# Semaphore waits of all five engines written as direct wait_ge calls with explicit first-image guards, and the x prefetch schedule restated in closed form

A Trainium2 kernel in raw Bass, reviewed for correctness before it was run.

## The reference

~~~python
import numpy as np
import jax
import jax.numpy as jnp
def _softmax(x, axis=-1):
    return jax.nn.softmax(x, axis=axis)
def _gelu(x):
    return jax.nn.gelu(x, approximate=True)
def _silu(x):
    return jax.nn.silu(x)
def _sigmoid(x):
    return jax.nn.sigmoid(x)
def _layernorm(x, axis=-1, eps=1e-5):
    m = jnp.mean(x, axis=axis, keepdims=True)
    v = jnp.var(x, axis=axis, keepdims=True)
    return (x - m) / jnp.sqrt(v + eps)
def _scatter_add(tgt, idx, src, axis=0):
    return tgt.at[idx].add(src)
def _segment_sum(src, seg, n):
    return jax.ops.segment_sum(src, seg, n)
kernel_name = 'mk_conv_seq_d1_conv_nhwc768_752565'
def setup_inputs(seed: int = 0):
    np.random.seed(seed)
    _w = jnp.asarray
    def _rec_inputs():
        import jax
        import jax.numpy as jnp
        _gk = jax.random.key(seed)
        x = -4.65e-05 + 0.9999 * jax.random.normal(jax.random.fold_in(_gk, 1), (16, 64, 64, 768), jnp.float32)
        return x
    x = _rec_inputs()
    def _L0_conv_setup():
        import jax, jax.numpy as jnp
        import numpy as np
        RATE = 0.25
        def _low_mask(w, h):
            line = int((w * h * RATE) ** 0.5 // 2)
            m = np.zeros((w, h), dtype=np.float32)
            m[w // 2 - line:w // 2 + line, h // 2 - line:h // 2 + line] = 1.0
            return jnp.asarray(m)
        def fft_low(x):
            xb = jnp.transpose(x, (0, 3, 2, 1))
            w, h = (xb.shape[-2], xb.shape[-1])
            mask = _low_mask(w, h)
            fft = jnp.fft.fftshift(jnp.fft.fft2(xb, norm='forward'), axes=(-2, -1))
            fft = fft * mask
            inv = jnp.fft.ifft2(jnp.fft.ifftshift(fft, axes=(-2, -1)), norm='forward').real
            inv = jnp.abs(inv)
            return jnp.transpose(inv, (0, 3, 2, 1))
        key = jax.random.key(seed)
        k_x, k_w1, k_b1, k_w2, k_b2 = jax.random.split(key, 5)
        B, H, W, C = (16, 64, 64, 768)
        Dh = int(C * 0.25)
        s1 = 1.0 / np.sqrt(C)
        s2 = 1.0 / np.sqrt(Dh)
        return {'x': jax.random.normal(k_x, (B, H, W, C), dtype=jnp.float32), 'W1': jax.random.uniform(k_w1, (Dh, C), jnp.float32, -s1, s1), 'b1': jax.random.uniform(k_b1, (Dh,), jnp.float32, -s1, s1), 'W2': jax.random.uniform(k_w2, (C, Dh), jnp.float32, -s2, s2), 'b2': jax.random.uniform(k_b2, (C,), jnp.float32, -s2, s2)}
    _L0_conv_all = _L0_conv_setup()
    _L0_conv_in = {k: v for k, v in _L0_conv_all.items() if k in ('W1', 'b1', 'W2', 'b2', )}
    del _L0_conv_all
    return {
        "x": x,
        "L0_conv_W1": _L0_conv_in["W1"],
        "L0_conv_b1": _L0_conv_in["b1"],
        "L0_conv_W2": _L0_conv_in["W2"],
        "L0_conv_b2": _L0_conv_in["b2"],
    }
def reference(x, L0_conv_W1, L0_conv_b1, L0_conv_W2, L0_conv_b2):
    import jax
    import jax.numpy as jnp
    def _L0_conv_ref(x, W1, b1, W2, b2):
        import jax, jax.numpy as jnp
        import numpy as np
        RATE = 0.25
        def _low_mask(w, h):
            line = int((w * h * RATE) ** 0.5 // 2)
            m = np.zeros((w, h), dtype=np.float32)
            m[w // 2 - line:w // 2 + line, h // 2 - line:h // 2 + line] = 1.0
            return jnp.asarray(m)
        def fft_low(x):
            xb = jnp.transpose(x, (0, 3, 2, 1))
            w, h = (xb.shape[-2], xb.shape[-1])
            mask = _low_mask(w, h)
            fft = jnp.fft.fftshift(jnp.fft.fft2(xb, norm='forward'), axes=(-2, -1))
            fft = fft * mask
            inv = jnp.fft.ifft2(jnp.fft.ifftshift(fft, axes=(-2, -1)), norm='forward').real
            inv = jnp.abs(inv)
            return jnp.transpose(inv, (0, 3, 2, 1))
        xs = jnp.einsum('bhwc,dc->bhwd', x, W1) + b1
        xs = jax.nn.gelu(xs, approximate=False)
        xs = fft_low(xs)
        xs = jnp.einsum('bhwd,cd->bhwc', xs, W2) + b2
        return x + xs
    def _gn(v, G=32, eps=1e-5):
        B_, H_, W_, C_ = v.shape
        g = v.reshape(B_, H_, W_, G, C_ // G)
        m = jnp.mean(g, axis=(1, 2, 4), keepdims=True)
        s = jnp.var(g, axis=(1, 2, 4), keepdims=True)
        return ((g - m) / jnp.sqrt(s + eps)).reshape(v.shape)
    def _ln_c(v, eps=1e-6):
        m = jnp.mean(v, axis=-1, keepdims=True)
        s = jnp.var(v, axis=-1, keepdims=True)
        return (v - m) / jnp.sqrt(s + eps)
    def _ln_t(v, eps=1e-5):
        m = jnp.mean(v, axis=-1, keepdims=True)
        s = jnp.var(v, axis=-1, keepdims=True)
        return (v - m) / jnp.sqrt(s + eps)
    def _to_tokens(v):
        B_, H_, W_, C_ = v.shape
        return v.reshape(B_, H_ * W_, C_)
    def _from_tokens(t, like):
        return t.reshape(like.shape)
    x = _L0_conv_ref(x, L0_conv_W1, L0_conv_b1, L0_conv_W2, L0_conv_b2)
    return x
_drawn_inputs = setup_inputs
def setup_inputs(seed=0):
    import zlib
    import numpy as np
    out = dict(_drawn_inputs(seed))
    spreads = {}
    factors = {'L0_conv_b1': 8.0}
    for name, (base, spread) in spreads.items():
        noise = np.random.default_rng([zlib.crc32(name.encode()), seed]).standard_normal(out[name].shape)
        drawn = base * np.exp(spread * noise) if base else spread * noise
        out[name] = jnp.asarray(drawn.astype(out[name].dtype))
    for name, factor in factors.items():
        out[name] = (out[name] * factor).astype(out[name].dtype)
    return out
~~~

## The kernel before

This version passed the check below.

~~~python
from contextlib import ExitStack
import concourse.bass as bass
from concourse import mybir
F32 = mybir.dt.float32
F32R = mybir.dt.float32r
ALU = mybir.AluOpType
ACT = mybir.ActivationFunctionType
P = 128
IMAGES, H, W, C, D = 16, 64, 64, 768, 192
KC = C // P
TILES = H * W // P
PAIRS = TILES // 2
GROUP = 4
GROUPS = TILES // GROUP
DB = D - P
HALF = C // 2
BLOCKS = 4
UNITS = TILES * KC // BLOCKS
UPP = UNITS // PAIRS
XT_SLOTS = 4
AHEAD = 2
LAG = 6
HALVES = 2 * TILES
CHUNK = 8
CHUNKS = W // 2 // CHUNK
COLS_LOADS = 16 * 6
YBANKS = 3
def lowpass_kernel(nc, x, w1t, b1, w2t, b2, identity, filter_w, filter_h, corner_in, corner_out, out):
    x_v = x.rearrange("b h w c -> b (h w) c").rearrange("b (t p) c -> b p t c", p=P)
    out_v = out.rearrange("b h w c -> b (h w) c").rearrange("b (t p) c -> b p t c", p=P)
    rows = nc.dram_tensor("filtered_rows", (H, W, D), F32, kind="Internal").ap()
    rows_in = rows.rearrange("(t a) w d -> (a w) t d", a=2)
    ctx = ExitStack()
    with ctx:
        def sb(name, shape, dt=F32):
            return ctx.enter_context(nc.sbuf_tensor(name, shape, dt))
        def sem(name):
            return ctx.enter_context(nc.semaphore(name))
        xs = sb("xs", [P, TILES, C])
        w1s = sb("w1s", [P, KC, 2 * D], F32R)
        w2a_hi = sb("w2a_hi", [P, C], F32R)
        w2a_lo = sb("w2a_lo", [P, C], F32R)
        w2b_hi = sb("w2b_hi", [P, C], F32R)
        w2b_lo = sb("w2b_lo", [P, C], F32R)
        ident = sb("ident", [P, P])
        b1_rows = sb("b1_rows", [P, D])
        fw_hi = sb("fw_hi", [P, P], F32R)
        fw_lo = sb("fw_lo", [P, P], F32R)
        fh = sb("fh", [P, P])
        corner_w = sb("corner_w", [P, 4])
        corner_hw = sb("corner_hw", [P, 4 * P], F32R)
        xt_hi = sb("xt_hi", [P, XT_SLOTS, BLOCKS * P], F32R)
        xt_lo = sb("xt_lo", [P, XT_SLOTS, BLOCKS * P], F32R)
        hid = sb("hid", [P, 2, 2, D])
        hid_hi = sb("hid_hi", [P, 2, 2, D], F32R)
        hid_lo = sb("hid_lo", [P, 2, 2, D], F32R)
        filt = sb("filt", [P, 2, 2, D])
        cols_a = sb("cols_a", [P, 2, CHUNK, P])
        cols_b = sb("cols_b", [P, 2, 4, 2 * DB])
        diff = sb("diff", [P, D])
        corner_acc = sb("corner_acc", [P, D])
        corner = sb("corner", [P, 2 * P], F32R)
        ya_hi = sb("ya_hi", [P, TILES, P], F32R)
        ya_lo = sb("ya_lo", [P, TILES, P], F32R)
        yb = sb("yb", [P, TILES, P], F32R)
        y_abs = sb("y_abs", [P, 2, 4 * P])
        yb1 = sb("yb1", [P, 2, GROUP, P], F32R)
        ps = [ctx.enter_context(nc.psum_tensor(f"ps{n}", [P, 512], F32)) for n in range(8)]
        ps_xt = ps[0:2]
        ps_h = ps[2:4]
        ps_f = ps[4]
        ps_o = ps[5:8]
        ps_corner = ps[3]
        ps_y = [ps[0:3], ps[5:8]]
        s_const = sem("const_loaded")
        s_setup = sem("setup_done")
        s_chain = sem("setup_chain")
        s_x = [sem(f"x_loaded{g}") for g in range(GROUPS)]
        s_t = sem("transposed")
        s_xhi = sem("xt_hi_ready")
        s_xlo = sem("xt_lo_ready")
        s_m1 = sem("mm1_unit_done")
        s_sum = sem("hid_summed")
        s_pre = sem("hid_pre_ready")
        s_gelu = sem("gelu_done")
        s_hlo = sem("hid_lo_ready")
        s_f = sem("filtered_w")
        s_fs = sem("filtered_staged")
        s_fw = [sem(f"rows_written{n}") for n in range(2)]
        s_cols = [sem(f"cols_loaded{n}") for n in range(2)]
        s_diff = sem("corner_diff")
        s_acc = sem("corner_acc_done")
        s_cmm = sem("corner_sums_done")
        s_chi = sem("corner_hi_ready")
        s_corner = sem("corner_ready")
        s_y = sem("y_bank_done")
        s_yhi = sem("y_hi_ready")
        s_ylo = sem("y_lo_ready")
        s_yb1 = sem("yb1_ready")
        s_o = sem("out_half_done")
        s_add = sem("out_half_added")
        s_out = [sem(f"stored{g}") for g in range(GROUPS)]
        block = ctx.enter_context(nc.Block())
        def y_columns(y, c, v):
            return y[:].rearrange("p t (a n) -> p (t a) n", a=4)[:, :, CHUNK * c + 4 * v:CHUNK * c + 4 * v + 4]
        def wait(eng, s, per_image, i, n):
            if isinstance(i, int):
                if per_image * i + n > 0:
                    eng.wait_ge(s, per_image * i + n)
            else:
                eng.wait_ge(s, i * per_image + n)
        def steps(a, c):
            if a and c:
                return [(s - LAG if s >= LAG else None, s if s < PAIRS else None) for s in range(PAIRS + LAG)]
            return [(s if a else None, s if c else None) for s in range(PAIRS)]
        def turns(eng, turn):
            turn(0, True, False)
            with eng.Fori(1, IMAGES) as i:
                turn(i, True, True)
            turn(IMAGES, False, True)
        def unit_ahead(q, j):
            n = UPP * q + j + AHEAD
            return n if n < UNITS else None
        OUT_HALVES = [(0, 1), (2,), (3,)]
        @block.sync
        def _(sp):
            stage = xs[:, TILES - GROUP, :]
            sp.dma_start(xs[:, TILES - 2:TILES, :].rearrange("p t (k d) -> p (t k) d", d=D)[:, 0:KC, :],
                         w1t.rearrange("(k p) d -> p k d", p=P)).then_inc(s_const, 16)
            sp.dma_start(stage, w2t[0:P, :]).then_inc(s_const, 16)
            for r in range(2):
                sp.dma_start(xs[r * DB:(r + 1) * DB, TILES - GROUP + 1, :], w2t[P:D, :]).then_inc(s_const, 16)
            for r in (64, 96):
                sp.dma_start(xs[r:r + 1, TILES - GROUP - 1, :], b2.rearrange("(a c) -> a c", a=1)).then_inc(s_const, 16)
            sp.dma_start(b1_rows[:], b1.partition_broadcast(P)).then_inc(s_const, 16)
            sp.dma_start(ident[:], identity).then_inc(s_const, 16)
            sp.dma_start(xs[:, TILES - GROUP - 2, 0:P], filter_w).then_inc(s_const, 16)
            sp.dma_start(fh[:], filter_h).then_inc(s_const, 16)
            sp.dma_start(corner_w[:], corner_in).then_inc(s_const, 16)
            sp.dma_start(xs[:, TILES - GROUP - 2, P:5 * P], corner_out).then_inc(s_const, 16)
            def load_x(i, g):
                wait(sp, s_out[g], 16, i, 0)
                sp.dma_start(xs[:, GROUP * g:GROUP * (g + 1), :], x_v[i, :, GROUP * g:GROUP * (g + 1), :]).then_inc(s_x[g], 16)
            def store(i, g):
                wait(sp, s_add, HALVES, i, 2 * GROUP * (g + 1))
                sp.dma_start(out_v[i, :, GROUP * g:GROUP * (g + 1), :], xs[:, GROUP * g:GROUP * (g + 1), :]).then_inc(s_out[g], 16)
            def write_rows(i, q):
                wait(sp, s_fs, PAIRS, i, q + 1)
                sp.dma_start(rows_in[:, 2 * q:2 * q + 2, :], filt[:, q % 2, :, :]).then_inc(s_fw[q % 2], 16)
            def read_cols(i, c):
                if c == 0:
                    for n in range(2):
                        wait(sp, s_fw[n], 16 * PAIRS // 2, i, PAIRS // 2 * 16)
                wait(sp, s_y, YBANKS * CHUNKS, i, YBANKS * (c - 1))
                for w2 in range(2):
                    wc = w2 * W // 2 + CHUNK * c
                    hs = slice(w2 * H, (w2 + 1) * H)
                    sp.dma_start(cols_a[hs, c % 2, :, :], rows[:, wc:wc + CHUNK, 0:P]).then_inc(s_cols[c % 2], 16)
                    for v in range(2):
                        sp.dma_start(cols_b[hs, c % 2, :, v * DB:(v + 1) * DB],
                                     rows[:, wc + 4 * v:wc + 4 * v + 4, P:D]).then_inc(s_cols[c % 2], 16)
            def turn(i, a, c):
                if not c:
                    for g in range(GROUPS):
                        if g == GROUPS - 2:
                            sp.wait_ge(s_setup, 1)
                        load_x(i, g)
                pending = []
                for s, (q, r) in enumerate(steps(a, c)):
                    if r is not None and r % 2 == 1:
                        store(i - 1, r // 2)
                        pending.append((s + 1, r // 2))
                    if q is not None and q >= 1:
                        write_rows(i, q - 1)
                    if a and c and pending and pending[0][0] <= s:
                        load_x(i, pending.pop(0)[1])
                if a:
                    for _, g in pending if c else []:
                        load_x(i, g)
                    write_rows(i, PAIRS - 1)
                    for n in range(CHUNKS):
                        read_cols(i, n)
            turns(sp, turn)
            for g in range(GROUPS):
                sp.wait_ge(s_out[g], 16 * IMAGES)
            for n in range(2):
                sp.wait_ge(s_fw[n], 16 * PAIRS // 2 * IMAGES)
        @block.tensor
        def _(pe):
            pe.wait_ge(s_setup, 1)
            def transpose_unit(i, n):
                if n * BLOCKS % (GROUP * KC) == 0:
                    wait(pe, s_x[n * BLOCKS // (GROUP * KC)], 16, i, 16)
                if n >= 2:
                    wait(pe, s_xlo, UNITS, i, n - 1)
                elif n == 0:
                    wait(pe, s_ylo, YBANKS * CHUNKS, i, 0)
                for b in range(BLOCKS):
                    t, k = divmod(BLOCKS * n + b, KC)
                    ins = nc.tensor.transpose(ps_xt[n % 2][:, b * P:(b + 1) * P], xs[:, t, k * P:(k + 1) * P], ident[:])
                ins.then_inc(s_t, 1)
            def mm1_unit(i, n):
                wait(pe, s_xlo, UNITS, i, n + 1)
                for b in range(BLOCKS):
                    t, k = divmod(BLOCKS * n + b, KC)
                    if k == 0:
                        wait(pe, s_pre, TILES, i, t - 1)
                    hi = xt_hi[:, n % XT_SLOTS, b * P:(b + 1) * P]
                    lo = xt_lo[:, n % XT_SLOTS, b * P:(b + 1) * P]
                    nc.tensor.matmul(ps_h[t % 2][:, 0:2 * D], hi, w1s[:, k, :], start=k == 0, stop=False)
                    ins = nc.tensor.matmul(ps_h[t % 2][:, D:2 * D], lo, w1s[:, k, 0:D], start=False, stop=k == KC - 1)
                ins.then_inc(s_m1, 1)
            def filter_w_pair(i, q):
                wait(pe, s_hlo, PAIRS, i, q + 1)
                wait(pe, s_fs, PAIRS, i, q)
                hi, lo = (m[:, q % 2, :, :].rearrange("p t d -> p (t d)") for m in (hid_hi, hid_lo))
                nc.tensor.matmul(ps_f[:, 0:2 * D], fw_hi[:], hi, start=True, stop=False)
                nc.tensor.matmul(ps_f[:, 0:2 * D], fw_lo[:], hi, start=False, stop=False)
                nc.tensor.matmul(ps_f[:, 0:2 * D], fw_hi[:], lo, start=False, stop=True).then_inc(s_f, 1)
            def corner_sums(i):
                wait(pe, s_acc, PAIRS, i, PAIRS)
                wait(pe, s_pre, TILES, i, TILES)
                nc.tensor.matmul(ps_corner[0:4, 0:D], corner_w[:], corner_acc[:], start=True, stop=True).then_inc(s_cmm, 1)
            def filter_h_chunk(i, c):
                banks = ps_y[c % 2]
                wait(pe, s_cols[c % 2], COLS_LOADS * CHUNKS // 2, i, COLS_LOADS * (c // 2 + 1))
                if c == 0:
                    wait(pe, s_corner, 1, i, 1)
                    wait(pe, s_xlo, UNITS, i, UNITS)
                elif c == 1:
                    wait(pe, s_add, HALVES, i, 0)
                else:
                    wait(pe, s_yhi, YBANKS * CHUNKS, i, YBANKS * (c - 1))
                for v in range(2):
                    nc.tensor.matmul(banks[v][:], corner[:, 0:P], corner_hw[:], start=True, stop=False)
                    for m in range(4):
                        ins = nc.tensor.matmul(banks[v][:, m * P:(m + 1) * P], cols_a[:, c % 2, 4 * v + m, :], fh[:],
                                               start=False, stop=m == 3)
                    ins.then_inc(s_y, 1)
                nc.tensor.matmul(banks[2][:], corner[:, P:2 * P], corner_hw[:], start=True, stop=False)
                for m in range(4):
                    ins = nc.tensor.matmul(banks[2][:, m * P:(m + 1) * P], cols_b[:, c % 2, m, :], fh[:],
                                           start=False, stop=m == 3)
                ins.then_inc(s_y, 1)
            def out_half(i, u):
                t, f = divmod(u, 2)
                if u == 0:
                    wait(pe, s_ylo, YBANKS * CHUNKS, i, YBANKS * CHUNKS)
                if u >= 3:
                    wait(pe, s_add, HALVES, i, u - 2)
                o = ps_o[u % 3][:, 0:HALF]
                n = slice(f * HALF, (f + 1) * HALF)
                nc.tensor.matmul(o, ya_hi[:, t, :], w2a_hi[:, n], start=True, stop=False)
                nc.tensor.matmul(o, ya_hi[:, t, :], w2a_lo[:, n], start=False, stop=False)
                nc.tensor.matmul(o, ya_lo[:, t, :], w2a_hi[:, n], start=False, stop=False)
                nc.tensor.matmul(o, yb[:, t, :], w2b_hi[:, n], start=False, stop=False)
                if u % (2 * GROUP) == 0:
                    wait(pe, s_yb1, GROUPS, i, t // GROUP + 1)
                nc.tensor.matmul(o, yb1[:, t // GROUP % 2, t % GROUP, :], w2b_lo[:, n], start=False, stop=True).then_inc(s_o, 1)
            def turn(i, a, c):
                for q, r in steps(a, c):
                    for j in range(UPP):
                        if q is not None:
                            if q == 0 and j == 0:
                                for n in range(AHEAD):
                                    transpose_unit(i, n)
                            if unit_ahead(q, j) is not None:
                                transpose_unit(i, unit_ahead(q, j))
                            mm1_unit(i, UPP * q + j)
                            if j == 1 and q >= 1:
                                filter_w_pair(i, q - 1)
                        if r is not None:
                            for u in OUT_HALVES[j]:
                                out_half(i - 1, 4 * r + u)
                if a:
                    filter_w_pair(i, PAIRS - 1)
                    corner_sums(i)
                    for n in range(CHUNKS):
                        filter_h_chunk(i, n)
            turns(pe, turn)
        @block.scalar
        def _(act):
            def xt_hi_unit(i, n):
                wait(act, s_t, UNITS, i, n + 1)
                wait(act, s_m1, UNITS, i, n - XT_SLOTS + 1)
                nc.scalar.activation(xt_hi[:, n % XT_SLOTS, :], ps_xt[n % 2][:], ACT.Copy).then_inc(s_xhi, 1)
            def gelu_pair(i, q):
                wait(act, s_pre, TILES, i, 2 * q + 2)
                wait(act, s_f, PAIRS, i, q - 1)
                pre = hid[:, q % 2, :, :]
                nc.scalar.activation(hid_hi[:, q % 2, :, :], pre, ACT.Gelu)
                nc.scalar.activation(pre, pre, ACT.Gelu).then_inc(s_gelu, 1)
            def stage_filtered(i, q):
                wait(act, s_f, PAIRS, i, q + 1)
                wait(act, s_fw[q % 2], 16 * PAIRS // 2, i, 16 * (q // 2))
                nc.scalar.activation(filt[:, q % 2, :, :].rearrange("p t d -> p (t d)"), ps_f[:, 0:2 * D], ACT.Copy).then_inc(s_fs, 1)
            def y_hi_bank(i, c, v):
                wait(act, s_y, YBANKS * CHUNKS, i, YBANKS * c + v + 1)
                bank = ps_y[c % 2][v][:].rearrange("p (m n) -> p n m", m=4)
                n = YBANKS * c + v
                wait(act, s_ylo, YBANKS * CHUNKS, i, n - 1)
                nc.scalar.activation(y_abs[:, n % 2, :], ps_y[c % 2][v][:], ACT.Abs)
                if v < 2:
                    nc.scalar.activation(y_columns(ya_hi, c, v), bank, ACT.Abs).then_inc(s_yhi, 1)
                else:
                    nc.scalar.activation(y_columns(yb, c, 0)[0:DB], bank[0:DB], ACT.Abs)
                    nc.scalar.activation(y_columns(yb, c, 1)[DB:P], bank[DB:P], ACT.Abs).then_inc(s_yhi, 1)
            def yb1_group(i, g):
                if g == 0:
                    wait(act, s_yhi, YBANKS * CHUNKS, i, YBANKS * CHUNKS)
                    wait(act, s_ylo, YBANKS * CHUNKS, i, YBANKS * CHUNKS)
                if g >= 2:
                    wait(act, s_o, HALVES, i, 2 * GROUP * (g - 1))
                src = yb[:, GROUP * g:GROUP * (g + 1), :].rearrange("p t (a c v m) -> p (t a) c v m", a=4, v=2, m=4)
                dst = yb1[:, g % 2, :, :].rearrange("p t (a c v m) -> p (t a) c v m", a=4, v=2, m=4)
                nc.scalar.activation(dst[0:DB, :, :, 0, :], src[0:DB, :, :, 0, :].bitcast(F32), ACT.Copy)
                nc.scalar.activation(dst[0:DB, :, :, 1, :], src[DB:P, :, :, 1, :].bitcast(F32), ACT.Copy).then_inc(s_yb1, 1)
            def turn(i, a, c):
                if c:
                    yb1_group(i - 1, 0)
                for q, r in steps(a, c):
                    for j in range(UPP):
                        if q is not None:
                            if q == 0 and j == 0:
                                for n in range(AHEAD):
                                    xt_hi_unit(i, n)
                            if unit_ahead(q, j) is not None:
                                xt_hi_unit(i, unit_ahead(q, j))
                            if q >= 1 and j == 0:
                                gelu_pair(i, q - 1)
                            if q >= 1 and j == 2:
                                stage_filtered(i, q - 1)
                        if r is not None and r % 2 == 0 and j == 1 and r // 2 + 1 < GROUPS:
                            yb1_group(i - 1, r // 2 + 1)
                if a:
                    gelu_pair(i, PAIRS - 1)
                    stage_filtered(i, PAIRS - 1)
                    for n in range(CHUNKS):
                        for v in range(YBANKS):
                            y_hi_bank(i, n, v)
            turns(act, turn)
        @block.vector
        def _(dve):
            chain = [0]
            def link(ins):
                chain[0] += 1
                ins.then_inc(s_chain, 1)
                dve.wait_ge(s_chain, chain[0])
            dve.wait_ge(s_const, 16 * 12)
            w1f = xs[:, TILES - 2:TILES, :].rearrange("p t (k d) -> p (t k) d", d=D)[:, 0:KC, :]
            w2af, w2bf, b2f = (xs[:, TILES - GROUP + n, :] for n in (0, 1, -1))
            fwf = xs[:, TILES - GROUP - 2, 0:P]
            nc.vector.memset(corner[:].bitcast(F32), 0.0)
            nc.vector.memset(w2b_lo[DB:P, :].bitcast(F32), 0.0)
            nc.vector.memset(yb1[DB:P, :, :, :].bitcast(F32), 1.0)
            nc.vector.tensor_copy(w1s[:, :, 0:D], w1f)
            nc.vector.tensor_copy(w2a_hi[:], w2af)
            nc.vector.tensor_copy(w2b_hi[:], w2bf)
            nc.vector.tensor_copy(corner_hw[:], xs[:, TILES - GROUP - 2, P:5 * P])
            link(nc.vector.tensor_copy(fw_hi[:], fwf))
            nc.vector.tensor_tensor(w1s[:, :, D:2 * D], w1f, w1s[:, :, 0:D].bitcast(F32), ALU.subtract)
            nc.vector.tensor_tensor(w2a_lo[:], w2af, w2a_hi[:].bitcast(F32), ALU.subtract)
            nc.vector.tensor_tensor(w2b_lo[0:DB, :], w2bf[0:DB], w2b_hi[0:DB, :].bitcast(F32), ALU.subtract)
            nc.vector.tensor_tensor(fw_lo[:], fwf, fw_hi[:].bitcast(F32), ALU.subtract)
            nc.vector.tensor_copy(w2b_lo[DB:DB + 1, :], b2f[DB:DB + 1])
            link(nc.vector.tensor_copy(w2b_lo[96:97, :], b2f[96:97]))
            nc.vector.tensor_tensor(w2b_lo[96:97, :], b2f[96:97], w2b_lo[96:97, :].bitcast(F32), ALU.subtract).then_inc(s_setup, 1)
            def xt_lo_unit(i, n):
                wait(dve, s_xhi, UNITS, i, n + 1)
                nc.vector.tensor_tensor(xt_lo[:, n % XT_SLOTS, :], ps_xt[n % 2][:], xt_hi[:, n % XT_SLOTS, :].bitcast(F32),
                                        ALU.subtract).then_inc(s_xlo, 1)
            def hid_sum(i, t):
                wait(dve, s_m1, UNITS, i, -(-KC * (t + 1) // BLOCKS))
                if t % 2 == 0:
                    wait(dve, s_acc, PAIRS, i, t // 2 - 1)
                nc.vector.tensor_tensor(hid[:, t // 2 % 2, t % 2, :], ps_h[t % 2][:, D:2 * D], b1_rows[:], ALU.add).then_inc(s_sum, 1)
            def hid_pre(i, t):
                wait(dve, s_sum, TILES, i, t + 1)
                h = hid[:, t // 2 % 2, t % 2, :]
                nc.vector.tensor_tensor(h, ps_h[t % 2][:, 0:D], h, ALU.add).then_inc(s_pre, 1)
            def hid_lo_pair(i, q):
                wait(dve, s_gelu, PAIRS, i, q + 1)
                wait(dve, s_f, PAIRS, i, q - 1)
                nc.vector.tensor_tensor(hid_lo[:, q % 2, :, :], hid[:, q % 2, :, :], hid_hi[:, q % 2, :, :].bitcast(F32),
                                        ALU.subtract).then_inc(s_hlo, 1)
            def corner_split(i):
                wait(dve, s_cmm, 1, i, 1)
                nc.vector.tensor_copy(corner[0:4, 0:D], ps_corner[0:4, 0:D])
                nc.vector.tensor_copy(corner[0:4, D:2 * P], ps_corner[0:4, P:D]).then_inc(s_chi, 1)
                wait(dve, s_chi, 1, i, 1)
                nc.vector.tensor_tensor(corner[32:36, 0:D], ps_corner[0:4, 0:D], corner[0:4, 0:D].bitcast(F32), ALU.subtract)
                nc.vector.tensor_tensor(corner[32:36, D:2 * P], ps_corner[0:4, P:D], corner[0:4, D:2 * P].bitcast(F32),
                                        ALU.subtract).then_inc(s_corner, 1)
            def y_lo_bank(i, c, v):
                wait(dve, s_yhi, YBANKS * CHUNKS, i, YBANKS * c + v + 1)
                bank = y_abs[:, (YBANKS * c + v) % 2, :].rearrange("p (m n) -> p n m", m=4)
                def lo(dst, src, hi):
                    return nc.vector.tensor_tensor(dst, src, hi.bitcast(F32), ALU.subtract)
                if v < 2:
                    lo(y_columns(ya_lo, c, v), bank, y_columns(ya_hi, c, v)).then_inc(s_ylo, 1)
                else:
                    lo(y_columns(yb, c, 0)[DB:P], bank[0:DB], y_columns(yb, c, 0)[0:DB])
                    lo(y_columns(yb, c, 1)[0:DB], bank[DB:P], y_columns(yb, c, 1)[DB:P]).then_inc(s_ylo, 1)
            def add_half(i, u):
                wait(dve, s_o, HALVES, i, u + 1)
                t, f = divmod(u, 2)
                x_half = xs[:, t, f * HALF:(f + 1) * HALF]
                nc.vector.tensor_tensor(x_half, ps_o[u % 3][:, 0:HALF], x_half, ALU.add).then_inc(s_add, 1)
            def turn(i, a, c):
                for q, r in steps(a, c):
                    for j in range(UPP):
                        if q is not None:
                            if q == 0 and j == 0:
                                for n in range(AHEAD):
                                    xt_lo_unit(i, n)
                            if unit_ahead(q, j) is not None:
                                xt_lo_unit(i, unit_ahead(q, j))
                            if q >= 1 and j == 0:
                                hid_lo_pair(i, q - 1)
                            if j >= 1:
                                hid_sum(i, 2 * q + j - 1)
                                hid_pre(i, 2 * q + j - 1)
                        if r is not None:
                            for u in OUT_HALVES[j]:
                                add_half(i - 1, 4 * r + u)
                if a:
                    hid_lo_pair(i, PAIRS - 1)
                    corner_split(i)
                    for n in range(CHUNKS):
                        for v in range(YBANKS):
                            y_lo_bank(i, n, v)
            turns(dve, turn)
        @block.gpsimd
        def _(pool):
            def turn(i, a, c):
                if not a:
                    return
                for q in range(PAIRS):
                    wait(pool, s_gelu, PAIRS, i, q + 1)
                    if q == 0:
                        wait(pool, s_cmm, 1, i, 0)
                        nc.gpsimd.tensor_tensor(corner_acc[:], hid[:, 0, 0, :], hid[:, 0, 1, :], ALU.subtract).then_inc(s_acc, 1)
                        continue
                    wait(pool, s_acc, PAIRS, i, q)
                    nc.gpsimd.tensor_tensor(diff[:], hid[:, q % 2, 0, :], hid[:, q % 2, 1, :], ALU.subtract).then_inc(s_diff, 1)
                    wait(pool, s_diff, PAIRS - 1, i, q)
                    nc.gpsimd.tensor_tensor(corner_acc[:], corner_acc[:], diff[:], ALU.add).then_inc(s_acc, 1)
            turns(pool, turn)
def filters():
    import numpy as np
    n = np.arange(H)
    line = int((W * H * 0.25) ** 0.5 // 2)
    freq = np.arange(-line, line)
    d = n[:, None] - n[None, :]
    real = np.cos(2 * np.pi * freq[:, None, None] * d / H).sum(0) / H
    cos, sin = np.array([1, 0, -1, 0])[n % 4], np.array([0, 1, 0, -1])[n % 4]
    filter_w = np.kron(np.eye(2), real)
    filter_h = np.einsum("uv,hg->uhgv", np.eye(2), real).reshape(P, P)
    corner_in = np.zeros((2, W, 4))
    for a in range(2):
        corner_in[a, :, 2 * a] = cos / (H * W)
        corner_in[a, :, 2 * a + 1] = sin / (H * W)
    spread = np.zeros((P, 4, H, 2))
    for m in range(4):
        for w2 in range(2):
            terms = (-sin * sin[m], sin * cos[m], cos * sin[m], -cos * cos[m])
            for j, term in enumerate(terms):
                spread[j, m, :, w2] = spread[32 + j, m, :, w2] = term
    f = np.float32
    return {"identity": np.eye(P, dtype=f), "filter_w": filter_w.astype(f), "filter_h": filter_h.astype(f),
            "corner_in": corner_in.reshape(P, 4).astype(f), "corner_out": spread.reshape(P, 4 * P).astype(f)}
def kernel(x, L0_conv_W1, L0_conv_b1, L0_conv_W2, L0_conv_b2):
    import numpy as np
    import concourse.bacc as bacc
    from concourse.bass_utils import run_bass_kernel_spmd
    arrays = {
        "x": np.ascontiguousarray(x),
        "w1t": np.ascontiguousarray(np.asarray(L0_conv_W1).T),
        "b1": np.ascontiguousarray(L0_conv_b1),
        "w2t": np.ascontiguousarray(np.asarray(L0_conv_W2).T),
        "b2": np.ascontiguousarray(L0_conv_b2),
        **filters(),
    }
    nc = bacc.Bacc("TRN2", target_bir_lowering=False, num_devices=1, dynamic_dma_scratch_size=1024)
    aps = [nc.dram_tensor(f"{name}_dram", a.shape, mybir.dt.from_np(a.dtype), kind="ExternalInput").ap()
           for name, a in arrays.items()]
    out = nc.dram_tensor("out_dram", arrays["x"].shape, F32, kind="ExternalOutput").ap()
    lowpass_kernel(nc, *aps, out)
    result = run_bass_kernel_spmd(nc, [{f"{name}_dram": a for name, a in arrays.items()}], core_ids=[0])
    return result.results[0]["out_dram"]
~~~

## The change

The change removes the `wait` helper, which skipped non-positive targets at build time, and writes each target as an explicit expression in the image index. A small `later(i)` predicate guards the waits that have nothing to wait for in the first image. The sync engine's `pending` list becomes a direct rule for which x group to reload at which step. The first transpose of an image now waits on the PSUM readers of the previous image (`s_yhi`) instead of the later `s_ylo`.

~~~diff
--- before.py
+++ after.py
@@ -102,14 +102,10 @@
         s_out = [sem(f"stored{g}") for g in range(GROUPS)]
         block = ctx.enter_context(nc.Block())
         def y_columns(y, c, v):
             return y[:].rearrange("p t (a n) -> p (t a) n", a=4)[:, :, CHUNK * c + 4 * v:CHUNK * c + 4 * v + 4]
-        def wait(eng, s, per_image, i, n):
-            if isinstance(i, int):
-                if per_image * i + n > 0:
-                    eng.wait_ge(s, per_image * i + n)
-            else:
-                eng.wait_ge(s, i * per_image + n)
+        def later(i):
+            return not isinstance(i, int) or i > 0
         def steps(a, c):
             if a and c:
                 return [(s - LAG if s >= LAG else None, s if s < PAIRS else None) for s in range(PAIRS + LAG)]
             return [(s if a else None, s if c else None) for s in range(PAIRS)]
@@ -138,21 +134,23 @@
             sp.dma_start(fh[:], filter_h).then_inc(s_const, 16)
             sp.dma_start(corner_w[:], corner_in).then_inc(s_const, 16)
             sp.dma_start(xs[:, TILES - GROUP - 2, P:5 * P], corner_out).then_inc(s_const, 16)
             def load_x(i, g):
-                wait(sp, s_out[g], 16, i, 0)
+                if later(i):
+                    sp.wait_ge(s_out[g], 16 * i)
                 sp.dma_start(xs[:, GROUP * g:GROUP * (g + 1), :], x_v[i, :, GROUP * g:GROUP * (g + 1), :]).then_inc(s_x[g], 16)
             def store(i, g):
-                wait(sp, s_add, HALVES, i, 2 * GROUP * (g + 1))
+                sp.wait_ge(s_add, HALVES * i + 2 * GROUP * (g + 1))
                 sp.dma_start(out_v[i, :, GROUP * g:GROUP * (g + 1), :], xs[:, GROUP * g:GROUP * (g + 1), :]).then_inc(s_out[g], 16)
             def write_rows(i, q):
-                wait(sp, s_fs, PAIRS, i, q + 1)
+                sp.wait_ge(s_fs, PAIRS * i + q + 1)
                 sp.dma_start(rows_in[:, 2 * q:2 * q + 2, :], filt[:, q % 2, :, :]).then_inc(s_fw[q % 2], 16)
             def read_cols(i, c):
                 if c == 0:
                     for n in range(2):
-                        wait(sp, s_fw[n], 16 * PAIRS // 2, i, PAIRS // 2 * 16)
-                wait(sp, s_y, YBANKS * CHUNKS, i, YBANKS * (c - 1))
+                        sp.wait_ge(s_fw[n], 16 * PAIRS // 2 * (i + 1))
+                if c >= 2 or later(i):
+                    sp.wait_ge(s_y, YBANKS * (CHUNKS * i + c - 1))
                 for w2 in range(2):
                     wc = w2 * W // 2 + CHUNK * c
                     hs = slice(w2 * H, (w2 + 1) * H)
                     sp.dma_start(cols_a[hs, c % 2, :, :], rows[:, wc:wc + CHUNK, 0:P]).then_inc(s_cols[c % 2], 16)
@@ -164,20 +162,16 @@
                     for g in range(GROUPS):
                         if g == GROUPS - 2:
                             sp.wait_ge(s_setup, 1)
                         load_x(i, g)
-                pending = []
                 for s, (q, r) in enumerate(steps(a, c)):
                     if r is not None and r % 2 == 1:
                         store(i - 1, r // 2)
-                        pending.append((s + 1, r // 2))
                     if q is not None and q >= 1:
                         write_rows(i, q - 1)
-                    if a and c and pending and pending[0][0] <= s:
-                        load_x(i, pending.pop(0)[1])
+                    if a and c and s % 2 == 0 and 2 <= s <= PAIRS:
+                        load_x(i, s // 2 - 1)
                 if a:
-                    for _, g in pending if c else []:
-                        load_x(i, g)
                     write_rows(i, PAIRS - 1)
                     for n in range(CHUNKS):
                         read_cols(i, n)
             turns(sp, turn)
@@ -189,49 +183,50 @@
         def _(pe):
             pe.wait_ge(s_setup, 1)
             def transpose_unit(i, n):
                 if n * BLOCKS % (GROUP * KC) == 0:
-                    wait(pe, s_x[n * BLOCKS // (GROUP * KC)], 16, i, 16)
+                    pe.wait_ge(s_x[n * BLOCKS // (GROUP * KC)], 16 * (i + 1))
                 if n >= 2:
-                    wait(pe, s_xlo, UNITS, i, n - 1)
-                elif n == 0:
-                    wait(pe, s_ylo, YBANKS * CHUNKS, i, 0)
+                    pe.wait_ge(s_xlo, UNITS * i + n - 1)
+                elif n == 0 and later(i):
+                    pe.wait_ge(s_yhi, YBANKS * CHUNKS * i)
                 for b in range(BLOCKS):
                     t, k = divmod(BLOCKS * n + b, KC)
                     ins = nc.tensor.transpose(ps_xt[n % 2][:, b * P:(b + 1) * P], xs[:, t, k * P:(k + 1) * P], ident[:])
                 ins.then_inc(s_t, 1)
             def mm1_unit(i, n):
-                wait(pe, s_xlo, UNITS, i, n + 1)
+                pe.wait_ge(s_xlo, UNITS * i + n + 1)
                 for b in range(BLOCKS):
                     t, k = divmod(BLOCKS * n + b, KC)
-                    if k == 0:
-                        wait(pe, s_pre, TILES, i, t - 1)
+                    if k == 0 and (t >= 2 or later(i)):
+                        pe.wait_ge(s_pre, TILES * i + t - 1)
                     hi = xt_hi[:, n % XT_SLOTS, b * P:(b + 1) * P]
                     lo = xt_lo[:, n % XT_SLOTS, b * P:(b + 1) * P]
                     nc.tensor.matmul(ps_h[t % 2][:, 0:2 * D], hi, w1s[:, k, :], start=k == 0, stop=False)
                     ins = nc.tensor.matmul(ps_h[t % 2][:, D:2 * D], lo, w1s[:, k, 0:D], start=False, stop=k == KC - 1)
                 ins.then_inc(s_m1, 1)
             def filter_w_pair(i, q):
-                wait(pe, s_hlo, PAIRS, i, q + 1)
-                wait(pe, s_fs, PAIRS, i, q)
+                pe.wait_ge(s_hlo, PAIRS * i + q + 1)
+                if q >= 1 or later(i):
+                    pe.wait_ge(s_fs, PAIRS * i + q)
                 hi, lo = (m[:, q % 2, :, :].rearrange("p t d -> p (t d)") for m in (hid_hi, hid_lo))
                 nc.tensor.matmul(ps_f[:, 0:2 * D], fw_hi[:], hi, start=True, stop=False)
                 nc.tensor.matmul(ps_f[:, 0:2 * D], fw_lo[:], hi, start=False, stop=False)
                 nc.tensor.matmul(ps_f[:, 0:2 * D], fw_hi[:], lo, start=False, stop=True).then_inc(s_f, 1)
             def corner_sums(i):
-                wait(pe, s_acc, PAIRS, i, PAIRS)
-                wait(pe, s_pre, TILES, i, TILES)
+                pe.wait_ge(s_acc, PAIRS * (i + 1))
+                pe.wait_ge(s_pre, TILES * (i + 1))
                 nc.tensor.matmul(ps_corner[0:4, 0:D], corner_w[:], corner_acc[:], start=True, stop=True).then_inc(s_cmm, 1)
             def filter_h_chunk(i, c):
                 banks = ps_y[c % 2]
-                wait(pe, s_cols[c % 2], COLS_LOADS * CHUNKS // 2, i, COLS_LOADS * (c // 2 + 1))
+                pe.wait_ge(s_cols[c % 2], COLS_LOADS * CHUNKS // 2 * i + COLS_LOADS * (c // 2 + 1))
                 if c == 0:
-                    wait(pe, s_corner, 1, i, 1)
-                    wait(pe, s_xlo, UNITS, i, UNITS)
-                elif c == 1:
-                    wait(pe, s_add, HALVES, i, 0)
-                else:
-                    wait(pe, s_yhi, YBANKS * CHUNKS, i, YBANKS * (c - 1))
+                    pe.wait_ge(s_corner, i + 1)
+                    pe.wait_ge(s_xlo, UNITS * (i + 1))
+                elif c == 1 and later(i):
+                    pe.wait_ge(s_add, HALVES * i)
+                elif c >= 2:
+                    pe.wait_ge(s_yhi, YBANKS * CHUNKS * i + YBANKS * (c - 1))
                 for v in range(2):
                     nc.tensor.matmul(banks[v][:], corner[:, 0:P], corner_hw[:], start=True, stop=False)
                     for m in range(4):
                         ins = nc.tensor.matmul(banks[v][:, m * P:(m + 1) * P], cols_a[:, c % 2, 4 * v + m, :], fh[:],
@@ -244,19 +239,19 @@
                 ins.then_inc(s_y, 1)
             def out_half(i, u):
                 t, f = divmod(u, 2)
                 if u == 0:
-                    wait(pe, s_ylo, YBANKS * CHUNKS, i, YBANKS * CHUNKS)
+                    pe.wait_ge(s_ylo, YBANKS * CHUNKS * (i + 1))
                 if u >= 3:
-                    wait(pe, s_add, HALVES, i, u - 2)
+                    pe.wait_ge(s_add, HALVES * i + u - 2)
                 o = ps_o[u % 3][:, 0:HALF]
                 n = slice(f * HALF, (f + 1) * HALF)
                 nc.tensor.matmul(o, ya_hi[:, t, :], w2a_hi[:, n], start=True, stop=False)
                 nc.tensor.matmul(o, ya_hi[:, t, :], w2a_lo[:, n], start=False, stop=False)
                 nc.tensor.matmul(o, ya_lo[:, t, :], w2a_hi[:, n], start=False, stop=False)
                 nc.tensor.matmul(o, yb[:, t, :], w2b_hi[:, n], start=False, stop=False)
                 if u % (2 * GROUP) == 0:
-                    wait(pe, s_yb1, GROUPS, i, t // GROUP + 1)
+                    pe.wait_ge(s_yb1, GROUPS * i + t // GROUP + 1)
                 nc.tensor.matmul(o, yb1[:, t // GROUP % 2, t % GROUP, :], w2b_lo[:, n], start=False, stop=True).then_inc(s_o, 1)
             def turn(i, a, c):
                 for q, r in steps(a, c):
                     for j in range(UPP):
@@ -280,38 +275,42 @@
             turns(pe, turn)
         @block.scalar
         def _(act):
             def xt_hi_unit(i, n):
-                wait(act, s_t, UNITS, i, n + 1)
-                wait(act, s_m1, UNITS, i, n - XT_SLOTS + 1)
+                act.wait_ge(s_t, UNITS * i + n + 1)
+                if n >= XT_SLOTS or later(i):
+                    act.wait_ge(s_m1, UNITS * i + n - XT_SLOTS + 1)
                 nc.scalar.activation(xt_hi[:, n % XT_SLOTS, :], ps_xt[n % 2][:], ACT.Copy).then_inc(s_xhi, 1)
             def gelu_pair(i, q):
-                wait(act, s_pre, TILES, i, 2 * q + 2)
-                wait(act, s_f, PAIRS, i, q - 1)
+                act.wait_ge(s_pre, TILES * i + 2 * q + 2)
+                if q >= 2 or later(i):
+                    act.wait_ge(s_f, PAIRS * i + q - 1)
                 pre = hid[:, q % 2, :, :]
                 nc.scalar.activation(hid_hi[:, q % 2, :, :], pre, ACT.Gelu)
                 nc.scalar.activation(pre, pre, ACT.Gelu).then_inc(s_gelu, 1)
             def stage_filtered(i, q):
-                wait(act, s_f, PAIRS, i, q + 1)
-                wait(act, s_fw[q % 2], 16 * PAIRS // 2, i, 16 * (q // 2))
+                act.wait_ge(s_f, PAIRS * i + q + 1)
+                if q >= 2 or later(i):
+                    act.wait_ge(s_fw[q % 2], 16 * (PAIRS // 2 * i + q // 2))
                 nc.scalar.activation(filt[:, q % 2, :, :].rearrange("p t d -> p (t d)"), ps_f[:, 0:2 * D], ACT.Copy).then_inc(s_fs, 1)
             def y_hi_bank(i, c, v):
-                wait(act, s_y, YBANKS * CHUNKS, i, YBANKS * c + v + 1)
+                act.wait_ge(s_y, YBANKS * CHUNKS * i + YBANKS * c + v + 1)
                 bank = ps_y[c % 2][v][:].rearrange("p (m n) -> p n m", m=4)
                 n = YBANKS * c + v
-                wait(act, s_ylo, YBANKS * CHUNKS, i, n - 1)
+                if n >= 2 or later(i):
+                    act.wait_ge(s_ylo, YBANKS * CHUNKS * i + n - 1)
                 nc.scalar.activation(y_abs[:, n % 2, :], ps_y[c % 2][v][:], ACT.Abs)
                 if v < 2:
                     nc.scalar.activation(y_columns(ya_hi, c, v), bank, ACT.Abs).then_inc(s_yhi, 1)
                 else:
                     nc.scalar.activation(y_columns(yb, c, 0)[0:DB], bank[0:DB], ACT.Abs)
                     nc.scalar.activation(y_columns(yb, c, 1)[DB:P], bank[DB:P], ACT.Abs).then_inc(s_yhi, 1)
             def yb1_group(i, g):
                 if g == 0:
-                    wait(act, s_yhi, YBANKS * CHUNKS, i, YBANKS * CHUNKS)
-                    wait(act, s_ylo, YBANKS * CHUNKS, i, YBANKS * CHUNKS)
+                    act.wait_ge(s_yhi, YBANKS * CHUNKS * (i + 1))
+                    act.wait_ge(s_ylo, YBANKS * CHUNKS * (i + 1))
                 if g >= 2:
-                    wait(act, s_o, HALVES, i, 2 * GROUP * (g - 1))
+                    act.wait_ge(s_o, HALVES * i + 2 * GROUP * (g - 1))
                 src = yb[:, GROUP * g:GROUP * (g + 1), :].rearrange("p t (a c v m) -> p (t a) c v m", a=4, v=2, m=4)
                 dst = yb1[:, g % 2, :, :].rearrange("p t (a c v m) -> p (t a) c v m", a=4, v=2, m=4)
                 nc.scalar.activation(dst[0:DB, :, :, 0, :], src[0:DB, :, :, 0, :].bitcast(F32), ACT.Copy)
                 nc.scalar.activation(dst[0:DB, :, :, 1, :], src[DB:P, :, :, 1, :].bitcast(F32), ACT.Copy).then_inc(s_yb1, 1)
@@ -365,35 +364,36 @@
             nc.vector.tensor_copy(w2b_lo[DB:DB + 1, :], b2f[DB:DB + 1])
             link(nc.vector.tensor_copy(w2b_lo[96:97, :], b2f[96:97]))
             nc.vector.tensor_tensor(w2b_lo[96:97, :], b2f[96:97], w2b_lo[96:97, :].bitcast(F32), ALU.subtract).then_inc(s_setup, 1)
             def xt_lo_unit(i, n):
-                wait(dve, s_xhi, UNITS, i, n + 1)
+                dve.wait_ge(s_xhi, UNITS * i + n + 1)
                 nc.vector.tensor_tensor(xt_lo[:, n % XT_SLOTS, :], ps_xt[n % 2][:], xt_hi[:, n % XT_SLOTS, :].bitcast(F32),
                                         ALU.subtract).then_inc(s_xlo, 1)
             def hid_sum(i, t):
-                wait(dve, s_m1, UNITS, i, -(-KC * (t + 1) // BLOCKS))
-                if t % 2 == 0:
-                    wait(dve, s_acc, PAIRS, i, t // 2 - 1)
+                dve.wait_ge(s_m1, UNITS * i + -(-KC * (t + 1) // BLOCKS))
+                if t % 2 == 0 and (t >= 4 or later(i)):
+                    dve.wait_ge(s_acc, PAIRS * i + t // 2 - 1)
                 nc.vector.tensor_tensor(hid[:, t // 2 % 2, t % 2, :], ps_h[t % 2][:, D:2 * D], b1_rows[:], ALU.add).then_inc(s_sum, 1)
             def hid_pre(i, t):
-                wait(dve, s_sum, TILES, i, t + 1)
+                dve.wait_ge(s_sum, TILES * i + t + 1)
                 h = hid[:, t // 2 % 2, t % 2, :]
                 nc.vector.tensor_tensor(h, ps_h[t % 2][:, 0:D], h, ALU.add).then_inc(s_pre, 1)
             def hid_lo_pair(i, q):
-                wait(dve, s_gelu, PAIRS, i, q + 1)
-                wait(dve, s_f, PAIRS, i, q - 1)
+                dve.wait_ge(s_gelu, PAIRS * i + q + 1)
+                if q >= 2 or later(i):
+                    dve.wait_ge(s_f, PAIRS * i + q - 1)
                 nc.vector.tensor_tensor(hid_lo[:, q % 2, :, :], hid[:, q % 2, :, :], hid_hi[:, q % 2, :, :].bitcast(F32),
                                         ALU.subtract).then_inc(s_hlo, 1)
             def corner_split(i):
-                wait(dve, s_cmm, 1, i, 1)
+                dve.wait_ge(s_cmm, i + 1)
                 nc.vector.tensor_copy(corner[0:4, 0:D], ps_corner[0:4, 0:D])
                 nc.vector.tensor_copy(corner[0:4, D:2 * P], ps_corner[0:4, P:D]).then_inc(s_chi, 1)
-                wait(dve, s_chi, 1, i, 1)
+                dve.wait_ge(s_chi, i + 1)
                 nc.vector.tensor_tensor(corner[32:36, 0:D], ps_corner[0:4, 0:D], corner[0:4, 0:D].bitcast(F32), ALU.subtract)
                 nc.vector.tensor_tensor(corner[32:36, D:2 * P], ps_corner[0:4, P:D], corner[0:4, D:2 * P].bitcast(F32),
                                         ALU.subtract).then_inc(s_corner, 1)
             def y_lo_bank(i, c, v):
-                wait(dve, s_yhi, YBANKS * CHUNKS, i, YBANKS * c + v + 1)
+                dve.wait_ge(s_yhi, YBANKS * CHUNKS * i + YBANKS * c + v + 1)
                 bank = y_abs[:, (YBANKS * c + v) % 2, :].rearrange("p (m n) -> p n m", m=4)
                 def lo(dst, src, hi):
                     return nc.vector.tensor_tensor(dst, src, hi.bitcast(F32), ALU.subtract)
                 if v < 2:
@@ -401,9 +401,9 @@
                 else:
                     lo(y_columns(yb, c, 0)[DB:P], bank[0:DB], y_columns(yb, c, 0)[0:DB])
                     lo(y_columns(yb, c, 1)[0:DB], bank[DB:P], y_columns(yb, c, 1)[DB:P]).then_inc(s_ylo, 1)
             def add_half(i, u):
-                wait(dve, s_o, HALVES, i, u + 1)
+                dve.wait_ge(s_o, HALVES * i + u + 1)
                 t, f = divmod(u, 2)
                 x_half = xs[:, t, f * HALF:(f + 1) * HALF]
                 nc.vector.tensor_tensor(x_half, ps_o[u % 3][:, 0:HALF], x_half, ALU.add).then_inc(s_add, 1)
             def turn(i, a, c):
@@ -435,16 +435,17 @@
             def turn(i, a, c):
                 if not a:
                     return
                 for q in range(PAIRS):
-                    wait(pool, s_gelu, PAIRS, i, q + 1)
+                    pool.wait_ge(s_gelu, PAIRS * i + q + 1)
                     if q == 0:
-                        wait(pool, s_cmm, 1, i, 0)
+                        if later(i):
+                            pool.wait_ge(s_cmm, i)
                         nc.gpsimd.tensor_tensor(corner_acc[:], hid[:, 0, 0, :], hid[:, 0, 1, :], ALU.subtract).then_inc(s_acc, 1)
                         continue
-                    wait(pool, s_acc, PAIRS, i, q)
+                    pool.wait_ge(s_acc, PAIRS * i + q)
                     nc.gpsimd.tensor_tensor(diff[:], hid[:, q % 2, 0, :], hid[:, q % 2, 1, :], ALU.subtract).then_inc(s_diff, 1)
-                    wait(pool, s_diff, PAIRS - 1, i, q)
+                    pool.wait_ge(s_diff, (PAIRS - 1) * i + q)
                     nc.gpsimd.tensor_tensor(corner_acc[:], corner_acc[:], diff[:], ALU.add).then_inc(s_acc, 1)
             turns(pool, turn)
 def filters():
     import numpy as np
~~~

## The check

The check is the build for the chip, then a run in the instruction-level simulator with its race detector on. The run must end, and the outputs must be finite and agree with the reference within bounds. The ways it can end:

A. it passes
B. a data race: two accesses to the same memory (SBUF, PSUM or DRAM) that nothing orders, a PSUM bank conflict among them
C. a semaphore race: a wait that different increments can meet, or an increment or clear that is not ordered with a wait and can change what the wait sees
D. deadlock or hang: instructions wait on each other for ever, whether the build finds the cycle, the simulator stops, or the run times out
E. NaN or inf turns up in an output or on the way
F. wrong values: finite, but they differ from the reference by more than the check allows
G. a read of memory that was never written or still holds another tile's data, or an access out of bounds
H. the build refuses the kernel: no space, an operand or instruction that the hardware rules do not allow, or a check of the builder such as low-precision accumulation
I. the chip stops the program with an error

## The review, before the run

Constants: TILES 32, PAIRS 16, GROUPS 8, UNITS 48, UPP 3, HALVES 64, YBANKS*CHUNKS 12, COLS_LOADS 96. Increments are untouched, so the questions are whether each target is unchanged, whether each guard skips exactly the old non-positive cases, and whether the two rewritten places keep their order.

**Riskiest: the first transpose.** `elif n == 0 and later(i): pe.wait_ge(s_yhi, YBANKS * CHUNKS * i)` replaces a wait on `s_ylo`.
- `transpose_unit` writes `ps[0:2]`, and the following `mm1_unit` starts in `ps[2]`. These are the banks of `ps_y[0]`, last used by chunks 0 and 2 of the previous image.
- Their only reader is `y_hi_bank` on ScalarE. Its increment sits on the last activation of each bank, after the `y_abs` copy.
- `y_lo_bank` reads `y_abs`, `ya_hi` and `yb`, all SBUF, and never PSUM. So `s_yhi` at 12*i covers every reader.
- In a steady trip, `out_half(i - 1, 0)` runs at step 0 and waits for `s_ylo` at 12*i. Image i's transposes start at step 6 (LAG). The old ordering therefore still holds by program order.
- `s_yhi` has one incrementing engine and PE already waits on it, so no mixed increments arise.

**x prefetch.** The old list stored group g at s = 2g+1 and loaded it at s = 2g+2, after `write_rows`. The new rule `s % 2 == 0 and 2 <= s <= PAIRS` loads `s // 2 - 1` at s = 2..16, giving groups 0..7 in the same place. Steps run to 21, so the old drain after the loop was always empty. `load_x` still waits for `s_out[g]` at 16*i.

**Guards at i = 0**, where the old rule was target > 0:
- `read_cols`: 3*(c-1) > 0 means c >= 2. Matches.
- `mm1_unit`: t-1 > 0 means t >= 2. Matches.
- `xt_hi_unit`: n-3 > 0 means n >= 4 = XT_SLOTS. Matches.
- `gelu_pair` and `hid_lo_pair`: q-1 > 0 means q >= 2. Matches.
- `stage_filtered`: 16*(q//2) > 0 means q >= 2. Matches.
- `hid_sum`: t//2-1 > 0 with t even means t >= 4. Matches.
- `y_hi_bank`: n-1 > 0 means n >= 2. Matches.
- `filter_w_pair`: q >= 1. Pool's `s_cmm`: `later` only. Both match.
- `filter_h_chunk`: c = 1 at i = 0 falls past `elif c == 1 and later(i)` into `elif c >= 2`, which is false. No wait, as before.

In the `Fori` the index is not an int, so `later` is true and every wait is emitted, as the old else branch did.

**Targets and precedence.**
- `16 * PAIRS // 2 * (i + 1)` is 128*(i+1).
- `COLS_LOADS * CHUNKS // 2 * i` is 192*i.
- `16 * (PAIRS // 2 * i + q // 2)` is 128*i + 16*(q//2).
- `(PAIRS - 1) * i + q` is the old `s_diff` target.
- `UNITS * i + -(-KC * (t + 1) // BLOCKS)` keeps its ceiling; at t = 31 it is 48*(i+1).

Division touches only Python constants. Every target in the loop (i >= 1, or i-1 >= 0) is positive.

**Left-over helper calls.** Sync, tensor, scalar, vector and gpsimd were each checked. Every `wait(` call is replaced, including `hid_pre`, both in `corner_split` and all four on Pool, so no name is undefined.

**Unchanged.** Buffers, slot indices, the `ps_h`/`ps_corner` sharing, F32R splits, start/stop flags, DMAs and numerics are those of the passing version. The memsets that prevent uninitialised reads of `corner`, `w2b_lo` and `yb1` remain.

**Least trusted place.** The loop index now appears on the right of a Python int (`HALVES * i`) and bare (`pool.wait_ge(s_cmm, i)`). The old helper wrote `i * per_image + n`. If the expression type lacked the reflected product, the build would stop. Ordinary symbolic values support it, and `i - 1` and `x_v[i, ...]` already show that the index is a value.

Chances: A 93%, B 2%, C 0.5%, D 1%, E 0.3%, F 0.7%, G 0.3%, H 2%, I 0.2%.

Forecast: A.

## The result

The version passed the check.

## An earlier try

An earlier version of this change deadlocked:

~~~text
DeadlockException: Deadlock detected!
simulate(): machine quiescent with 47 timeline(s) still parked — deadlock:
  core 0 I-3332: parked on SemWait { wait: SyncWait { sync_type: semaphore, id: 116, ant_name: Some("hid_pre_ready"), wait_mode: sem_ge_imm, wait_value: Some(8), wait_reg: None }, receive_overhead_ns: 4 }
  core 0 I-4264: parked on SemWait { wait: SyncWait { sync_type: semaphore, id: 126, ant_name: Some("corner_acc_done"), wait_mode: sem_ge_imm, wait_value: Some(2), wait_reg: None }, receive_overhead_ns: 7 }
  core 0 I-4266: parked on DeviceAcquire { device: Engine { engine: DVE, component: WAIT_STAGE }, role: OTHER, parts: DeviceParts { mask: 65535, mode: 0 } }
  core 0 I-4268: parked on DeviceAcquire { device: Engine { engine: DVE, component: WAIT_STAGE }, role: OTHER, parts: DeviceParts { mask: 65535, mode: 0 } }
  core 0 I-4270: parked on DeviceAcquire { device: Engine { engine: DVE, component: WAIT_STAGE }, role: OTHER, parts: DeviceParts { mask: 65535, mode: 0 } }
  core 0 I-4272: parked on DeviceAcquire { device: Engine { engine: DVE, component: WAIT_STAGE }, role: OTHER, parts: DeviceParts { mask: 65535, mode: 0 } }
[cut]
~~~

From that version to this one:

~~~diff
--- before.py
+++ after.py
@@ -163,18 +163,14 @@
                         if g == GROUPS - 2:
                             sp.wait_ge(s_setup, 1)
                         load_x(i, g)
-                pending = []
                 for s, (q, r) in enumerate(steps(a, c)):
                     if r is not None and r % 2 == 1:
                         store(i - 1, r // 2)
-                        pending.append((s + 1, r // 2))
                     if q is not None and q >= 1:
                         write_rows(i, q - 1)
-                    if a and c and pending and pending[0][0] <= s:
-                        load_x(i, pending.pop(0)[1])
+                    if a and c and s % 2 == 0 and 2 <= s <= PAIRS:
+                        load_x(i, s // 2 - 1)
                 if a:
-                    for _, g in pending if c else []:
-                        load_x(i, g)
                     write_rows(i, PAIRS - 1)
                     for n in range(CHUNKS):
                         read_cols(i, n)
@@ -448,7 +444,7 @@
                         continue
                     pool.wait_ge(s_acc, PAIRS * i + q)
                     nc.gpsimd.tensor_tensor(diff[:], hid[:, q % 2, 0, :], hid[:, q % 2, 1, :], ALU.subtract).then_inc(s_diff, 1)
-                    pool.wait_ge(s_diff, PAIRS - 1 * i + q)
+                    pool.wait_ge(s_diff, (PAIRS - 1) * i + q)
                     nc.gpsimd.tensor_tensor(corner_acc[:], corner_acc[:], diff[:], ALU.add).then_inc(s_acc, 1)
             turns(pool, turn)
 def filters():
~~~

## Why

**The Pool accumulation, which the earlier try decides.** The earlier version wrote `pool.wait_ge(s_diff, PAIRS - 1 * i + q)`. Python reads that as 16 - i + q.

- In image 0 at q = 1 the target is 17. Pool's preceding subtract has raised `s_diff` only to 1.
- Every later `s_diff` increment stands behind this wait in Pool's own stream, so nothing could satisfy it.
- The add after the wait would have raised `s_acc` from 1 to 2. It never ran.
- On VectorE, `hid_sum(0, 4)` needs `s_acc` at 1 and passes. `hid_sum(0, 6)` needs 6 // 2 - 1 = 2 and parks, which is the printed `corner_acc_done` wait for 2.
- Six `hid_pre` results exist by then. ScalarE's `gelu_pair(0, 3)` needs 2*3 + 2 = 8, which fits the printed `hid_pre_ready` wait for 8.

Pool's own line is not among the lines printed, so its place in the chain comes from counting. Now `(PAIRS - 1) * i + q` gives 1 at q = 1 in image 0 and 15*i + q in general. That matches 15 increments per image. The wrong form agrees with the right one only at i = 1, where both give 15 + q. From i = 2 it would be too low: 15 at q = 1, where 31 is needed. That wait would be met before the subtract finished (not run).

**The guards.** To keep the old behaviour, at i = 0 each guard has to skip exactly the non-positive targets. `if t % 2 == 0 and (t >= 4 or later(i))` is a telling one. Tile 4 reuses the `hid` slot of tile 0, which Pool reads for `corner_acc`, and `s_acc` at 1 orders that read before the overwrite. A guard of `t >= 6` would leave the two unordered (not run).

**The prefetch.** `store` of group g runs at s = 2g + 1. `if a and c and s % 2 == 0 and 2 <= s <= PAIRS` loads group `s // 2 - 1` at s = 2g + 2, so the store comes first in the sync stream. With `s // 2` instead, s = 16 would ask for `s_out[8]`, which the list of eight does not hold, so Python would stop with an index error while the kernel is built. Apart from that, s = 2 would wait on `s_out[1]` for a store that the same stream issues only at s = 3, which is a hang in itself (not run). The last load, group 7, falls at s = 16, and the steps end at 21, so no group is left over.

**The first transpose.** `pe.wait_ge(s_yhi, YBANKS * CHUNKS * i)` asks for all 12 banks of each earlier image. ScalarE's `y_hi_bank` is the only reader of those filter results in PSUM, and its increment is on its last activation. `y_lo_bank` reads only SBUF. In a steady trip PE has also passed `out_half(i - 1, 0)`, six steps earlier, which waits for `s_ylo` at 12*i. The order is therefore held twice.

**What the evidence does not settle.** The step from the earlier try changes both the prefetch and the Pool target, so these two runs alone do not separate them. The kernel before passed with the same `pending` list, the printed counts fit the Pool target, and image 0 never uses the loading rule. The pass says nothing on speed, nor on whether every retained wait is needed.

## On a chip

The simulator pass does not show how the chip's Gelu table results, or its float32r products, compare with the reference. For Gelu this rests on the Trainium skill page "ScalarE: Activation LUTs", which says that each function is a piecewise cubic fitted to an error budget; for float32r nothing shown settles it. No chip run is shown.

## The review in hindsight

The forecast was right. The deciding step was to give each target a number and compare it with the old helper's, image 0 included. The line "`(PAIRS - 1) * i + q` is the old `s_diff` target" is the very place where the earlier try failed, and there the parentheses are the whole difference.

The review closed that place in one line under precedence and did not say what a slip would cost. The earlier try's value of 17 there stops Pool in image 0, then VectorE at tile 6, then ScalarE; a value that is too low would leave the add unordered with the subtract instead.

The place named least trusted, `HALVES * i` with the index on the right, was harmless. The earlier try already got past the build with targets in that form. The `s_yhi` argument held: the sole reader of those filter results in PSUM is on ScalarE, and the older `s_ylo` order survives through `out_half`.

## What to carry to other kernels

When a helper that computes semaphore targets is expanded by hand, put numbers into every target for the first trips and compare them with the increments made per trip. A constant that is itself a difference, such as one increment fewer per image than the step count, needs parentheses where it is multiplied; here the wrong form agreed with the right one at trip 1 and hung at trip 0. In a deadlock report, follow the printed wait values back to the engine whose next increment stands behind its own wait, since that engine may not be in the lines shown.
